# A change to a kernel

A Trainium2 kernel in raw Bass for eight cores. Each change is traced through the code before it is run; then its result is given, and at the end why.

## The inputs

From the reference program:

~~~python
kernel_name = 'mk_seq_postln_d1_jaxref_r8_d8bcbc'
_drawn_inputs = setup_inputs
def setup_inputs(seed: int=0):
    np.random.seed(seed)
    _w = jnp.asarray
    def _L0_attn_setup():
        import jax, jax.numpy as jnp
        import numpy as np
        NUM_HEADS = 16
        key = jax.random.key(seed)
        ks = jax.random.split(key, 5)
        B, S, D = (2, 256, 128)
        q = jax.random.normal(ks[0], (B, S, D), dtype=jnp.float32)
        k = jax.random.normal(ks[1], (B, S, D), dtype=jnp.float32)
        v = jax.random.normal(ks[2], (B, S, D), dtype=jnp.float32)
        in_w = jax.random.normal(ks[3], (3 * D, D), dtype=jnp.float32) * 0.02
        qkv_bias = jnp.zeros((3 * D,), dtype=jnp.float32)
        out_w = jax.random.normal(ks[4], (D, D), dtype=jnp.float32) * 0.02
        out_b = jnp.zeros((D,), dtype=jnp.float32)
        return {'q': q, 'k': k, 'v': v, 'in_w': in_w, 'qkv_bias': qkv_bias, 'out_w': out_w, 'out_b': out_b}
    _L0_attn_in = _L0_attn_setup()
    def _L0_ffn_setup():
        import jax, jax.numpy as jnp
        import numpy as np
        DIM = 128
        HIDDEN = 384
        SCALE = 1.0 / 127.0
        def _dequant(w_int, dtype):
            return w_int.astype(dtype) * jnp.asarray(SCALE, dtype)
        key = jax.random.key(seed)
        k_x, k_g, k_u, k_d = jax.random.split(key, 4)
        x = jax.random.normal(k_x, (4, 256, DIM), dtype=jnp.float32)
        w_gate = jax.random.randint(k_g, (HIDDEN, DIM), -127, 128, dtype=jnp.int32)
        w_up = jax.random.randint(k_u, (HIDDEN, DIM), -127, 128, dtype=jnp.int32)
        w_down = jax.random.randint(k_d, (DIM, HIDDEN), -127, 128, dtype=jnp.int32)
        return {'x': x, 'w_gate': w_gate, 'w_up': w_up, 'w_down': w_down}
    _L0_ffn_in = _L0_ffn_setup()
    _d = {'L0_attn_q': _L0_attn_in['q'], 'L0_attn_k': _L0_attn_in['k'], 'L0_attn_v': _L0_attn_in['v'], 'L0_attn_in_w': _L0_attn_in['in_w'], 'L0_attn_qkv_bias': _L0_attn_in['qkv_bias'], 'L0_attn_out_w': _L0_attn_in['out_w'], 'L0_attn_out_b': _L0_attn_in['out_b'], 'L0_ffn_w_gate': _L0_ffn_in['w_gate'], 'L0_ffn_w_up': _L0_ffn_in['w_up'], 'L0_ffn_w_down': _L0_ffn_in['w_down']}
    _x0 = _d['L0_attn_q']
    _d['L0_attn_q'] = jax.random.normal(jax.random.fold_in(jax.random.key(seed), 1), (8, 512, 128), dtype=_x0.dtype)
    del _x0
    return _d
def setup_inputs(seed=0):
    import zlib
    import numpy as np
    out = dict(_drawn_inputs(seed))
    spreads = {'L0_attn_qkv_bias': (0.0, 0.1), 'L0_attn_out_b': (0.0, 0.1)}
    factors = {'L0_attn_in_w': 8.0}
    for name, (base, spread) in spreads.items():
        noise = np.random.default_rng([zlib.crc32(name.encode()), seed]).standard_normal(out[name].shape)
        drawn = base * np.exp(spread * noise) if base else spread * noise
        out[name] = jnp.asarray(drawn.astype(out[name].dtype))
    for name, factor in factors.items():
        out[name] = (out[name] * factor).astype(out[name].dtype)
    return out
~~~

## The kernel

This version passes the check below. Parts that the changes do not touch are left out, as marked.

~~~python
from contextlib import ExitStack
import numpy as np
import concourse.bass as bass
from concourse import mybir
from concourse.bass_utils import run_bass_kernel_spmd
ALU = mybir.AluOpType
ACT = mybir.ActivationFunctionType
AX = mybir.AxisListType
F32 = mybir.dt.float32
BF16 = mybir.dt.bfloat16
I32 = mybir.dt.int32
NCORES = 8
P = 128
S = 512
D = 128
H = 16
HD = D // H
HID = 384
C = HID // P
J = 4
G = H // J
HALVES = 2
HALF = S // HALVES
NT = HALF // P
KT = S // P
UNITS = HALVES * G
TILES = NT * J
PAIRS = H // 2
SLOTS = 8
SHIFT_SLOTS = 2
Q_PART, K_PART = (0, 0, 0, 1, 1, 2), (0, 1, 2, 0, 1, 0)
Q_SLOT, K_SLOT = (2, 5, 7), (2, 3, 4)
PARTS = 3
HEAD_ROWS = HD * SLOTS
SHIFT_ROWS = 2 * TILES
OROWS = 32
BANKS = 3
LEAD, GROWTH = 12, 5
# ... lines 39 to 52 stand in the diff
    xT_in = nc.dram_tensor("xT_in", [P, S], F32, kind="ExternalInput").ap()
    later_in = nc.dram_tensor("later_in", [P, LATER], F32, kind="ExternalInput").ap()
    pick_in = nc.dram_tensor("pick_in", [P, 2, 2, PARTS, P], BF16, kind="ExternalInput").ap()
    ffn_in = nc.dram_tensor("ffn_in", [P, 3, HID], I32, kind="ExternalInput").ap()
    out = nc.dram_tensor("out", [S, D], F32, kind="ExternalOutput").ap()
    out_rows = out.rearrange("(h t p) d -> h p t d", h=HALVES, p=P)
    with ExitStack() as ctx:
        def sb(name, shape, dt=F32):
            return ctx.enter_context(nc.sbuf_tensor(name, shape, dt))
        def sem(name):
            return ctx.enter_context(nc.semaphore(name))
        first = sb("first", [P, FIRST])
        xT = sb("xT", [P, S])
        later = sb("later", [P, LATER])
        pick = sb("pick", [P, 2, 2, PARTS, P], BF16)
        w_int = sb("w_int", [P, 3, HID], I32)
        w_ffn = sb("w_ffn", [P, 3, HID])
        eps = sb("eps", [P, NT])
        minus_half = sb("minus_half", [P, NT])
        q_rest, k_rest = sb("q_rest", [P, S]), sb("k_rest", [P, S])
        q_parts, k_parts = sb("q_parts", [P, SLOTS, S], BF16), sb("k_parts", [P, SLOTS, S], BF16)
# ... lines 74 to 80 stand in the diff
        ident_bf = sb("ident_bf", [P, P], BF16)
        max_parts = sb("max_parts", [P, 2, 2, 2, TILES // 2], BF16)
        max_spread = sb("max_spread", [P, TILES // 2, P], BF16)
        shift_parts = sb("shift_parts", [SHIFT_ROWS, 2, P], BF16)
        probs = sb("probs", [P, 2, J, S])
        o_raw = sb("o_raw", [P, 2, HALF])
# ... lines 87 to 98 stand in the diff
        ps_o = ctx.enter_context(nc.psum_tensor("ps_o", [P, S], F32))
        ps_m = ctx.enter_context(nc.psum_tensor("ps_m", [P, S], F32))
        first_loaded, xT_loaded, later_loaded = sem("first_loaded"), sem("xT_loaded"), sem("later_loaded")
        pick_loaded = sem("pick_loaded")
        ffn_loaded = sem("ffn_loaded")
        warm_set = sem("warm_set")
        slots_set, ones_set, const_set = sem("slots_set"), sem("ones_set"), sem("const_set")
        q_made, k_made, v_made = sem("q_made"), sem("k_made"), sem("v_made")
        q_first, k_first = sem("q_first"), sem("k_first")
        q_rested, k_rested = sem("q_rested"), sem("k_rested")
        q_second, k_second = sem("q_second"), sem("k_second")
        q_split, k_split = sem("q_split"), sem("k_split")
        q_late_split, q_late_repeated = sem("q_late_split"), sem("q_late_repeated")
        q_repeated, k_repeated = sem("q_repeated"), sem("k_repeated")
        q_picked, k_picked = sem("q_picked"), sem("k_picked")
        q_stacked, k_stacked = sem("q_stacked"), [sem(f"k_stacked{p}") for p in range(2)]
        q_filled = [[sem(f"q_filled{half}_{p}") for p in range(PAIRS)] for half in range(HALVES)]
        k_filled = [sem(f"k_filled{p}") for p in range(PAIRS)]
        shift_filled = [sem(f"shift_filled{u}") for u in range(UNITS)]
        v_kept, v_filled = sem("v_kept"), sem("v_filled")
        w_scaled, x_bias_added = sem("w_scaled"), sem("x_bias_added")
        a_scored, a_reduced = sem("a_scored"), sem("a_reduced")
        max_split, shift_turned, shift_kept = sem("max_split"), sem("shift_turned"), sem("shift_kept")
        ident_made, spread_set = sem("ident_made"), sem("spread_set")
        b_scored, exp_done, pv_done = sem("b_scored"), sem("exp_done"), sem("pv_done")
        o_kept, o_turned, recip_made, o_rows_made = sem("o_kept"), sem("o_turned"), sem("recip_made"), sem("o_rows_made")
        rows_turned, rows_kept, out_made = sem("rows_turned"), sem("rows_kept"), sem("out_made")
        stats1, stats2, mv1, mv2 = sem("stats1"), sem("stats2"), sem("mv1"), sem("mv2")
        var1, var2, rstd1, rstd2 = sem("var1"), sem("var2"), sem("rstd1"), sem("rstd2")
        x1_made, x1T_made, x1T_kept = sem("x1_made"), sem("x1T_made"), sem("x1T_kept")
# ... lines 129 to 138 stand in the diff
            return (J * g + j) // 2, j % 2
        def scored_by(m):
            return min(UNITS * TILES, LEAD + m + min(m, GROWTH))
        block = ctx.enter_context(nc.Block())
        @block.sync
        def _(sp):
            sp.dma_start(first[:, :], first_in).then_inc(first_loaded, 16)
            sp.dma_start(pick[:, :, :, :, :], pick_in).then_inc(pick_loaded, 16)
            sp.dma_start(later[:, :], later_in).then_inc(later_loaded, 16)
# ... lines 148 to 152 left out
            def fill_k(p):
                sp.dma_start(k_stack[:, p, :], k_parts[2 * HD * p:2 * HD * (p + 1), :, :]).then_inc(k_filled[p], 16)
            def fill_shift(u):
                half, g = place(u)
                sp.wait_ge(shift_kept, u)
                sp.dma_start(q_stack[0:P:HEAD_ROWS // 2, half, g, :, :].rearrange("c j s -> c (j s)"),
                             shift_parts[:, u % 2, :]).then_inc(shift_filled[u], 16)
# ... lines 160 to 169 left out
            fill_shift(1)
            sp.wait_ge(q_late_repeated, 2)
            sp.wait_ge(q_late_split, 1)
            for g in range(G):
                fill_q(1, 2 * g)
                fill_q(1, 2 * g + 1)
                fill_shift(g + 2)
            fill_shift(2 * G - 2)
            for half in range(HALVES):
                sp.wait_ge(result_made, half + 1)
                sp.dma_start(out_rows[half], result[:, half, :, :]).then_inc(stored, 16)
            sp.wait_ge(stored, 16 * HALVES)
        @block.tensor
        def _(pe):
            pe.wait_ge(warm_set, 1)
            def keep_warm_in(bank, count):
                for _ in range(count):
                    pe.matmul(bank, warm[:, 0:P], warm[:, :], start=True, stop=True)
# ... lines 188 to 198 left out
            for part, ready in enumerate((k_first, k_second, k_split)):
                pe.wait_ge(ready, 2)
                for p in range(2):
                    last = pe.matmul(ps_a[:, 2 * p, :], pick[:, 1, p, part, :], k_parts[:, K_SLOT[part], :],
                                     start=(part == 0), stop=(part == PARTS - 1))
            last.then_inc(k_picked, 1)
            for ready in (q_first, q_second, q_split):
                pe.wait_ge(ready, 1)
            for p in range(2):
                for part in range(PARTS):
                    last = pe.matmul(ps_a[:, 1, cols[p]], pick[:, 0, p, part, :],
                                     q_parts[:, Q_SLOT[part], cols[0]],
                                     start=(part == 0), stop=(part == PARTS - 1))
            last.then_inc(q_picked, 1)
            pe.wait_ge(later_loaded, 16)
            for t in range(KT):
                last = pe.matmul(ps_m[:, t * P:(t + 1) * P], xT[:, t * P:(t + 1) * P], later[:, WV:WV + P],
                                 start=True, stop=True)
            last.then_inc(v_made, 1)
            def score_a(n):
                u, a = divmod(n, TILES)
                (half, g), (t, j) = place(u), divmod(a, J)
                p, hh = head(g, j)
                rows = slice(HEAD_ROWS * hh, HEAD_ROWS * (hh + 1))
# ... lines 223 to 229 left out
                if n >= BANKS:
                    pe.wait_ge(a_reduced, n - BANKS + 1)
                pe.matmul(ps_a[:, n % BANKS, :], q_stack[rows, half, g, j // 2, P * t:P * (t + 1)],
                          k_stack[rows, p, :], start=True, stop=True).then_inc(a_scored, 1)
            def score_b(m):
                u, b = divmod(m, TILES)
                (half, g), (kp, j) = place(u), divmod(b, J)
                p, hh = head(g, j)
                rows = slice(HEAD_ROWS * hh, HEAD_ROWS * (hh + 1))
                if b == 0:
                    pe.wait_ge(shift_filled[u], 2 if u in DIRECT else 16)
                if m >= BANKS:
                    pe.wait_ge(exp_done, m - BANKS + 1)
                else:
                    pe.wait_ge(*((k_rested, 1), (k_rested, 2), (q_rested, 1))[m])
                for i in range(2):
                    k0 = P * (2 * kp + i)
                    last = pe.matmul(ps_b[:, m % BANKS, HALF * i:HALF * (i + 1)], k_stack[rows, p, k0:k0 + P],
                                     q_stack[rows, half, g, j // 2, :], start=True, stop=True)
                last.then_inc(b_scored, 1)
            def weigh_values(u, kt):
                half, g = place(u)
                kp, i = divmod(kt, 2)
                if i == 0:
                    pe.wait_ge(exp_done, TILES * u + J * (kp + 1))
                if kt == 0:
                    pe.wait_ge(v_filled, g + 1)
                    if u == 0:
                        pe.wait_ge(q_rested, 2)
                    else:
                        pe.wait_ge(o_kept, u)
                for j in range(J):
                    last = pe.matmul(ps_o[OROWS * j:OROWS * (j + 1), 0:HALF], v_ones[:, g, kt, j, :],
# ... lines 263 to 268 stand in the diff
                if u in DIRECT:
                    for n in range(TILES // 2):
                        last = pe.matmul(ps_m[:, P * n:P * (n + 1)], max_spread[:, n, :], ident_bf[:, :],
                                         start=True, stop=True)
                else:
                    last = pe.matmul(ps_m[0:SHIFT_ROWS, 0:P], max_parts[:, u % 2, :, :, :]
                                     .rearrange("p h c n -> p (h c n)"), ident_bf[:, :], start=True, stop=True)
                last.then_inc(shift_turned, 1)
            def turn_outputs(u, free):
                pe.wait_ge(o_kept, u + 1)
                pe.wait_ge(*free)
# ... lines 280 to 326 stand in the diff
            for n in range(LEAD):
                score_a(n)
                if n == 0:
                    pe.wait_ge(q_rested, 1)
                if n < LEAD - 1:
                    keep_warm_in(ps_b[:, BANKS - 1, :], 1 if n else 2)
# ... lines 333 to 340 left out
            for m in range(UNITS * TILES):
                u, s = divmod(m, TILES)
                score_b(m)
                for n in range(scored_by(m), scored_by(m + 1)):
                    score_ahead(n)
                if s == 2 and u >= 1:
                    for kt in (2, 3):
                        weigh_values(u - 1, kt)
# ... lines 349 to 399 stand in the diff
            def second_part(rested, n, dst, src, done):
                act.wait_ge(rested, n + 1)
                act.copy(dst, src).then_inc(done, 1)
            cols = [slice(HALF * n, HALF * (n + 1)) for n in range(2)]
            bias_q, bias_k = first[:, BIAS_Q:BIAS_Q + 1], first[:, BIAS_K:BIAS_K + 1]
# ... lines 405 to 415 left out
            act.copy(q_stack[:, 0, 0, :, :].rearrange("p j s -> p (j s)"), ps_a[:, 1, :]).then_inc(q_stacked, 1)
            act.wait_ge(v_made, 1)
            act.copy(v_rows[:, :, :].rearrange("p t n -> p (t n)"), ps_m[:, :]).then_inc(v_kept, 1)
# ... lines 419 to 422 left out
            act.copy(q_parts[:, 6, cols[1]], q_parts[:, 5, cols[1]]).then_inc(q_late_repeated, 1)
            act.wait_ge(ffn_loaded, 16)
            for w, scale in enumerate((WEIGHT_SCALE, WEIGHT_SCALE, 0.5 * WEIGHT_SCALE)):
                act.mul(w_ffn[:, w, :], w_int[:, w, :], scale).then_inc(w_scaled, 1)
            def exponential(m):
                u, b = divmod(m, TILES)
                kp, j = divmod(b, J)
                act.wait_ge(b_scored, m + 1)
                if u >= 1:
                    act.wait_ge(pv_done, 2 * (u - 1) + kp + 1)
                act.activation(probs[:, kp, j, :], ps_b[:, m % BANKS, :], ACT.Exp, scale=SCORE_SCALE
                               ).then_inc(exp_done, 1)
            def keep_shift_rows(u, hh):
                half, g = place(u)
                row = HEAD_ROWS * hh
                act.wait_ge(shift_turned, u + 1)
                act.copy(q_stack[row:row + SHIFT_SLOTS, half, g, :, :].rearrange("c j s -> c (j s)"),
                         ps_m[row:row + SHIFT_SLOTS, :]).then_inc(shift_filled[u], 1)
            def keep_outputs(u):
                act.wait_ge(pv_done, 2 * u + 2)
# ... lines 443 to 460 stand in the diff
                u, s = divmod(m, TILES)
                exponential(m)
                if (u, s) == LAST_SHIFT:
                    keep_shift_rows(UNITS - 1, 0)
# ... lines 465 to 490 stand in the diff
            dve.memset(warm[:, :].bitcast(F32), 0.0).then_inc(warm_set, 1)
            for parts, word in ((q_parts, 0.0), (k_parts, TWO_ONES)):
                dve.memset(parts[:, 0:SHIFT_SLOTS, :].rearrange("p c s -> p (c s)").bitcast(F32), word
                           ).then_inc(slots_set, 1)
            cols = [slice(HALF * n, HALF * (n + 1)) for n in range(2)]
            bias_q, bias_k = first[:, BIAS_Q:BIAS_Q + 1], first[:, BIAS_K:BIAS_K + 1]
            def rest(part_made, n, rest_of, bank, bias, parts, done):
                dve.wait_ge(part_made, n + 1)
                dve.scalar_tensor_tensor(out=rest_of[:, cols[n]], in0=bank[:, 0:HALF], scalar=bias,
                                         in1=parts[:, 2, cols[n]], op0=ALU.add, op1=ALU.subtract).then_inc(done, 1)
# ... lines 501 to 505 left out
            def repeat(parts, to, part, columns, done):
                dve.tensor_copy(parts[:, to, columns], parts[:, part:part + 1, columns]
                                .to_broadcast(parts[:, to, columns].shape)).then_inc(done, 1)
# ... lines 509 to 521 left out
            def maxima(n):
# ... lines 523 to 525 left out
                at = NT * (j // 2) + t
                dve.tensor_reduce(neg_max[:, u % 2, j % 2, at:at + 1], ps_a[:, n % BANKS, :], AX.X, ALU.max,
                                  negate=True).then_inc(a_reduced, 1)
            def keep_shift(u):
                dve.wait_ge(shift_turned, u + 1)
                if u >= 3:
                    dve.wait_ge(shift_filled[u - 2], 16)
                dve.tensor_copy(shift_parts[:, u % 2, :], ps_m[0:SHIFT_ROWS, 0:P]).then_inc(shift_kept, 1)
            def keep_shift_rows(u, hh):
                half, g = place(u)
                row = HEAD_ROWS * hh
                dve.wait_ge(shift_turned, u + 1)
                dve.tensor_copy(q_stack[row:row + SHIFT_SLOTS, half, g, :, :].rearrange("c j s -> c (j s)"),
                                ps_m[row:row + SHIFT_SLOTS, :]).then_inc(shift_filled[u], 1)
            def sums_inverse(u):
                dve.wait_ge(o_turned, u + 1)
                turned = ps_m[:, 0:HALF].rearrange("p (t j r) -> p t j r", t=NT, j=J)
                dve.reciprocal(recip[:, u % 2, :, :], turned[:, :, :, HD]).then_inc(recip_made, 1)
            def finish_heads(u):
                half, g = place(u)
                turned = ps_m[:, 0:HALF].rearrange("p (t j r) -> p t j r", t=NT, j=J)
                dve.wait_ge(recip_made, u + 1)
                dve.tensor_tensor(o_rows[:, half, :, J * HD * g:J * HD * (g + 1)]
                                  .rearrange("p t (j d) -> p t j d", j=J), turned[:, :, :, 0:HD],
                                  recip[:, u % 2, :, :].rearrange("p t (j o) -> p t j o", o=1)
                                  .to_broadcast([P, NT, J, HD]), ALU.mult).then_inc(o_rows_made, 1)
            def statistics(half, made, y, norm, stats_done, mv_done):
                stats, mean_var = norm[:2]
                dve.wait_ge(made, half + 1)
                for t in range(NT):
                    dve.bn_stats(stats[:, half, t, :], y[t]).then_inc(stats_done, 1)
                for t in range(NT):
                    dve.wait_ge(stats_done, NT * half + t + 1)
                    last = dve.bn_aggr(mean_var[:, half, t, :], stats[:, half, t, :])
                last.then_inc(mv_done, 1)
            def inverse(norm, var_ready, done):
                _, _, std, rstd = norm
                dve.wait_ge(var_ready, 2)
                dve.reciprocal(rstd[:, 1, :], std[:, 1, :]).then_inc(done, 1)
            def normalize(half, dst, y, norm, rstd_ready, done):
                _, mean_var, _, rstd = norm
                dve.wait_ge(rstd_ready, half + 1)
                for t in range(NT):
# ... lines 569 to 587 stand in the diff
                    rest(q_first, 1, q_rest, ps_o, bias_q, q_parts, q_rested)
            for m in range(UNITS * TILES):
                u, s = divmod(m, TILES)
                for n in range(scored_by(m), scored_by(m + 1)):
                    maxima(n)
                    v, a = divmod(n - KEEP_AFTER, TILES)
                    if a == 0 and v > 1:
                        keep_shift(v - 1)
                if s == 7 and u >= 1:
                    sums_inverse(u - 1)
# ... lines 598 to 628 stand in the diff
            pool.wait_ge(q_rested, 2)
            pool.wait_ge(q_second, 2)
            pool.tensor_tensor(q_parts[:, Q_SLOT[2], HALF:2 * HALF], q_rest[:, HALF:2 * HALF], q_parts[:, Q_SLOT[1], HALF:2 * HALF],
                               ALU.subtract).then_inc(q_late_split, 1)
            pool.wait_ge(later_loaded, 16)
            pool.tensor_copy(ident_bf[:, :], ident).then_inc(ident_made, 1)
            pool.wait_ge(v_kept, 1)
            pool.wait_ge(ones_set, 1)
            for g in range(G):
                cols = slice(J * HD * g, J * HD * (g + 1))
                bias = later[:, V_BIAS:V_BIAS + P][:, cols].rearrange("p (o j d) -> p o j d", o=1, j=J)
                pool.tensor_tensor(v_ones[:, g, :, :, 0:HD], v_rows[:, :, cols].rearrange("p t (j d) -> p t j d", j=J),
                                   bias.to_broadcast([P, KT, J, HD]), ALU.add).then_inc(v_filled, 1)
# ... lines 642 to 644 left out
            def split_maxima(u):
# ... lines 646 to 650 left out
                pool.wait_ge(a_reduced, TILES * (u + 1))
                if u >= 2:
                    pool.wait_ge(shift_turned, u - 1)
# ... lines 654 to 656 left out
            def inverse_deviation(half, norm, mv_done, var_ready, ready):
                _, mean_var, var_eps, rstd = norm
                pool.wait_ge(mv_done, half + 1)
                pool.tensor_tensor(var_eps[:, half, :], mean_var[:, half, :, 1], eps[:, :], ALU.add
                                   ).then_inc(var_ready, 1)
                pool.wait_ge(var_ready, half + 1)
# ... lines 663 to 671 left out
def kernel(L0_attn_q, L0_attn_k, L0_attn_v, L0_attn_in_w, L0_attn_qkv_bias, L0_attn_out_w, L0_attn_out_b,
           L0_ffn_w_gate, L0_ffn_w_up, L0_ffn_w_down):
    x = np.asarray(L0_attn_q)
    in_w, qkv_bias = np.asarray(L0_attn_in_w), np.asarray(L0_attn_qkv_bias)
    ones = np.zeros((2, HD, SLOTS), np.float32)
    ones[:, :, 0:SHIFT_SLOTS] = 1.0
    pick = np.zeros((H, HD, 2, 2, PARTS, 2, HD, SLOTS), mybir.dt.np(BF16))
    for p in range(2):
        for hh in range(2):
            for d in range(HD):
                for slot in range(SLOTS - SHIFT_SLOTS):
                    for w, part in enumerate((Q_PART[slot], K_PART[slot])):
# ... lines 684 to 691 stand in the diff
    shared = {"first_in": np.ascontiguousarray(first), "later_in": np.ascontiguousarray(later),
              "ffn_in": np.ascontiguousarray(ffn), "pick_in": pick.reshape(P, 2, 2, PARTS, P)}
    in_maps = [{**shared, "xT_in": np.ascontiguousarray(x[c].T)} for c in range(NCORES)]
    res = run_bass_kernel_spmd(build_program(), in_maps, core_ids=list(range(NCORES)))
    return np.stack([res.results[c]["out"] for c in range(NCORES)])
~~~

## The check

Each version is built for the chip and then run in the instruction-level simulator with its race detector on. The run must end, and the outputs must be finite and agree with the reference within bounds. A version can fail by a data race, a semaphore race, a deadlock, NaN or inf, wrong values, a read of memory that it has not written, or a refusal by the build. The simulator fills memory that was never written with NaN and refuses most reads of bytes that still belong to an earlier tile.

## Change 1, to the kernel above

~~~diff
--- before.py
+++ after.py
@@ -39,14 +39,13 @@
 DIRECT = 0, UNITS - 1
 TURN_AFTER, KEEP_AFTER = 2, 1
 LAST_TURN, LAST_SHIFT = (UNITS - 2, 1), (UNITS - 2, 2)
-GATE_STEPS = ((UNITS - 2, 7), (UNITS - 1, 0), (UNITS - 1, 1))
-TANH_STEPS = ((UNITS - 1, 1), (UNITS - 1, 2), (UNITS - 1, 4))
 EPS = 1e-5
 WEIGHT_SCALE = 1.0 / 127.0
 SCORE_SCALE = 1.0 / float(HD) ** 0.5
 TWO_ONES = float(np.uint32(0x3F803F80).view(np.float32))
 WQ, WK, BIAS_Q, BIAS_K, ONES, FIRST = 0, P, 2 * P, 2 * P + 1, 2 * P + 2, 2 * P + 3
-WV, WO, V_BIAS, IDENT, O_BIAS, LATER = 0, P, 2 * P, 3 * P, 4 * P, 4 * P + 1
+WV, WO, WO_LAST, V_BIAS, IDENT, O_BIAS, LATER = 0, P, 2 * P, 3 * P, 4 * P, 5 * P, 5 * P + 1
+EARLY_ROWS = (G - 1) * J * HD
 def build_program():
     nc = bass.Bass("TRN2", target_bir_lowering=False)
     first_in = nc.dram_tensor("first_in", [P, FIRST], F32, kind="ExternalInput").ap()
@@ -74,7 +73,7 @@
         q_stack = sb("q_stack", [P, HALVES, G, 2, HALF], BF16)
         k_stack = sb("k_stack", [P, PAIRS, S], BF16)
         warm = sb("warm", [P, S], BF16)
-        primer = sb("primer", [P, 1])
+        primer = sb("primer", [P, 4])
         v_rows = sb("v_rows", [P, KT, P])
         v_ones = sb("v_ones", [P, G, KT, J, OROWS])
         neg_max = sb("neg_max", [P, 2, 2, TILES // 2])
@@ -87,12 +86,14 @@
         recip = sb("recip", [P, 2, NT, J])
         o_rows = sb("o_rows", [P, HALVES, NT, P])
         oT = sb("oT", [P, HALVES, HALF])
+        all_ones = sb("all_ones", [P, OROWS])
+        sums_recip, o_last = sb("sums_recip", [P, HALF]), sb("o_last", [P, HALF])
         xT_biased = sb("xT_biased", [P, S])
         x1, result = (sb(name, [P, HALVES, NT, P]) for name in ("x1", "result"))
         norm1, norm2 = ([sb(f"{name}{k}", [P, HALVES, NT, *width]) for name, width in
                          (("stats", (6,)), ("mean_var", (2,)), ("var_eps", ()), ("rstd", ()))] for k in (1, 2))
         x1T = sb("x1T", [P, HALVES, HALF])
-        tanh, gated = sb("tanh", [P, C, HALF]), sb("gated", [P, C, HALF])
+        tanh, gated = sb("tanh", [P, HALVES, C, HALF]), sb("gated", [P, HALVES, C, HALF])
         hidden = sb("hidden", [P, HALVES, C, HALF])
         ps_a = ctx.enter_context(nc.psum_tensor("ps_a", [P, BANKS, S], F32))
         ps_b = ctx.enter_context(nc.psum_tensor("ps_b", [P, BANKS, S], F32))
@@ -129,10 +130,15 @@
         gate_made, up_made, tanh_done = sem("gate_made"), sem("up_made"), sem("tanh_done")
         gated_done, hidden_done, down_made = sem("gated_done"), sem("hidden_done"), sem("down_made")
         result_made, stored = sem("result_made"), sem("stored")
+        last_sums, sums_inverted, o_last_made = sem("last_sums"), sem("sums_inverted"), sem("o_last_made")
+        all_ones_set, out_begun = sem("all_ones_set"), sem("out_begun")
         ident = later[:, IDENT:IDENT + P]
-        y1 = ((ps_a[:, 0, 0:P], ps_a[:, 1, 0:P]), (ps_m[:, 0:P], ps_o[:, 0:P]))
-        y2 = ps_a[:, 0, 0:P], ps_a[:, 1, 0:P]
-        up_banks = ps_o, ps_m, ps_a[:, 2, :]
+        ps_s = ps_a[:, 0, :]
+        y1 = (ps_a[:, 0, 0:P], ps_a[:, 1, 0:P]), (ps_b[:, 1, 0:P], ps_b[:, 2, 0:P])
+        y2 = (ps_a[:, 0, 0:P], ps_b[:, 0, 0:P]), (ps_b[:, 1, 0:P], ps_b[:, 2, 0:P])
+        x1T_banks = ps_a[:, 2, :], ps_m
+        gate_banks = (ps_a[:, 1, :], ps_a[:, 2, :], ps_o), (ps_b[:, 1, :], ps_b[:, 2, :], ps_m)
+        up_banks = tuple(bank[:, HALF:2 * HALF] for bank in gate_banks[0]), (ps_a[:, 1, :], ps_a[:, 2, :], ps_o)
         def place(u):
             return divmod(u, G)
         def head(g, j):
@@ -263,6 +269,18 @@
                                      probs[:, kp, j, HALF * i:HALF * (i + 1)], start=(kt == 0), stop=(kt == KT - 1))
                 if i == 1:
                     last.then_inc(pv_done, 1)
+            def sum_probs(kt):
+                kp, i = divmod(kt, 2)
+                if kt == 0:
+                    pe.wait_ge(all_ones_set, 1)
+                    pe.wait_ge(x1_made, 1)
+                if i == 0:
+                    pe.wait_ge(exp_done, TILES * (UNITS - 1) + J * (kp + 1))
+                for j in range(J):
+                    last = pe.matmul(ps_s[OROWS * j:OROWS * (j + 1), 0:HALF], all_ones[:, :],
+                                     probs[:, kp, j, HALF * i:HALF * (i + 1)], start=(kt == 0), stop=(kt == KT - 1))
+                if kt == KT - 1:
+                    last.then_inc(last_sums, 1)
             def turn_shift(u, free):
                 pe.wait_ge(max_split, 2 * u + 2)
                 pe.wait_ge(*free)
@@ -280,47 +298,60 @@
                 for t in range(NT):
                     last = pe.transpose(ps_m[:, t * P:(t + 1) * P], o_raw[:, u % 2, t * P:(t + 1) * P], ident)
                 last.then_inc(o_turned, 1)
-            def turn_rows(half, bank, free):
-                pe.wait_ge(o_rows_made, G * (half + 1))
+            def turn_rows(half, free):
+                pe.wait_ge(o_rows_made, G if half == 0 else UNITS - 1)
                 pe.wait_ge(*free)
-                for t in range(NT):
-                    last = pe.transpose(bank[:, t * P:(t + 1) * P], o_rows[:, half, t, :], ident)
+                rows = P if half == 0 else EARLY_ROWS
+                for t in range(NT):
+                    last = pe.transpose(ps_m[0:rows, t * P:(t + 1) * P], o_rows[:, half, t, 0:rows], ident)
                 last.then_inc(rows_turned, 1)
-            def residual_in(half, *free):
+            def residual_in(half, free):
                 pe.wait_ge(x_bias_added, 1)
-                for banks_free in free:
-                    pe.wait_ge(*banks_free)
+                pe.wait_ge(*free)
                 for t in range(NT):
                     at = HALF * half + P * t
                     pe.matmul(y1[half][t], xT_biased[:, at:at + P], ident, start=True, stop=False)
             def project_out(half):
                 pe.wait_ge(rows_kept, half + 1)
-                for t in range(NT):
-                    last = pe.matmul(y1[half][t], oT[:, half, t * P:(t + 1) * P],
-                                     later[:, WO:WO + P], start=False, stop=True)
+                rows = P if half == 0 else EARLY_ROWS
+                for t in range(NT):
+                    last = pe.matmul(y1[half][t], oT[0:rows, half, t * P:(t + 1) * P],
+                                     later[0:rows, WO:WO + P], start=False, stop=(half == 0))
+                if half == 0:
+                    last.then_inc(out_made, 1)
+            def project_last():
+                pe.wait_ge(o_last_made, 1)
+                for t in range(NT):
+                    last = pe.matmul(y1[1][t], o_last[:, t * P:(t + 1) * P], later[:, WO_LAST:WO_LAST + P],
+                                     start=False, stop=True)
                 last.then_inc(out_made, 1)
-            def turn_x1(half, bank, free):
+            def turn_x1(half, free):
                 pe.wait_ge(x1_made, half + 1)
                 pe.wait_ge(*free)
                 for t in range(NT):
-                    last = pe.transpose(bank[:, t * P:(t + 1) * P], x1[:, half, t, :], ident)
+                    last = pe.transpose(x1T_banks[half][:, t * P:(t + 1) * P], x1[:, half, t, :], ident)
                 last.then_inc(x1T_made, 1)
-            def gate(half, c, to):
+            def gate(half, c, *free):
                 pe.wait_ge(x1T_kept, half + 1)
                 pe.wait_ge(w_scaled, 3)
-                pe.matmul(to, w_ffn[:, 0, c * P:(c + 1) * P], x1T[:, half, :], start=True, stop=True
-                          ).then_inc(gate_made, 1)
-            def up(half, c, to):
-                pe.matmul(to, w_ffn[:, 1, c * P:(c + 1) * P], x1T[:, half, :], start=True, stop=True
-                          ).then_inc(up_made, 1)
-            def x1_in(half, free):
-                pe.wait_ge(*free)
-                for t in range(NT):
-                    pe.matmul(y2[t], x1T[:, half, t * P:(t + 1) * P], ident, start=True, stop=False)
+                for bank_free in free:
+                    pe.wait_ge(*bank_free)
+                pe.matmul(gate_banks[half][c][:, 0:HALF], w_ffn[:, 0, c * P:(c + 1) * P], x1T[:, half, :],
+                          start=True, stop=True).then_inc(gate_made, 1)
+            def up(half, c, *free):
+                for bank_free in free:
+                    pe.wait_ge(*bank_free)
+                pe.matmul(up_banks[half][c][:, 0:HALF], w_ffn[:, 1, c * P:(c + 1) * P], x1T[:, half, :],
+                          start=True, stop=True).then_inc(up_made, 1)
+            def x1_in(half, *free):
+                for banks_free in free:
+                    pe.wait_ge(*banks_free)
+                for t in range(NT):
+                    pe.matmul(y2[half][t], x1T[:, half, t * P:(t + 1) * P], ident, start=True, stop=False)
             def down(half, c):
                 pe.wait_ge(hidden_done, C * half + c + 1)
                 for t in range(NT):
-                    last = pe.matmul(y2[t], hidden[:, half, c, t * P:(t + 1) * P],
+                    last = pe.matmul(y2[half][t], hidden[:, half, c, t * P:(t + 1) * P],
                                      w_ffn[:, 2, c * P:(c + 1) * P], start=False, stop=(c == C - 1))
                 if c == C - 1:
                     last.then_inc(down_made, 1)
@@ -349,51 +380,55 @@
                 if (u, s) == LAST_TURN:
                     turn_shift(UNITS - 1, (o_rows_made, UNITS - 3))
                 if (u, s) == (G + 1, 3):
-                    turn_rows(0, ps_m, (shift_kept, u + 1))
+                    turn_rows(0, (shift_kept, u + 1))
                 if s == 6:
                     for kt in (0, 1):
                         weigh_values(u, kt)
                 if s == 6 and u >= 1:
                     turn_outputs(u - 1, (rows_kept, 1) if u == G + 1 else (shift_kept, u + 1)
                                  if u < G + 1 else (shift_filled[UNITS - 1], 2) if u == G + 2 else (o_rows_made, u - 1))
-                if (u, s) == (G + 1, 7):
+                if (u, s) == (G + 2, 0):
                     residual_in(0, (a_reduced, UNITS * TILES))
                     project_out(0)
-                if (u, s) == (G + 2, 5):
-                    turn_x1(0, ps_a[:, 2, :], (a_reduced, UNITS * TILES))
-                if (u, s) in GATE_STEPS:
-                    c = GATE_STEPS.index((u, s))
-                    gate(0, c, ps_a[:, c, 0:HALF])
-                    up(0, c, ps_a[:, c, HALF:2 * HALF])
-            pe.wait_ge(hidden_done, C)
-            keep_warm_in(ps_a[:, 2, :], 2)
-            for kt in (2, 3):
-                weigh_values(UNITS - 1, kt)
-            keep_warm_in(ps_a[:, 2, :], 3)
-            turn_outputs(UNITS - 1, (o_rows_made, UNITS - 1))
-            x1_in(0, (hidden_done, C))
-            for c in range(C - 1):
-                down(0, c)
-            turn_rows(1, ps_a[:, 2, :], (hidden_done, C))
-            residual_in(1, (o_rows_made, UNITS), (o_kept, UNITS))
+                if (u, s) == (G + 2, 4):
+                    turn_x1(0, (a_reduced, UNITS * TILES))
+                if (u, s) == (UNITS - 1, 6):
+                    sum_probs(0)
+                    sum_probs(1)
+                if (u, s) == (UNITS - 1, 7):
+                    turn_rows(1, (o_rows_made, UNITS - 1))
+            gate(0, 0)
+            residual_in(1, (exp_done, UNITS * TILES - 1))
             project_out(1)
-            down(0, C - 1)
-            pe.wait_ge(exp_done, UNITS * TILES)
-            keep_warm_in(ps_b[:, 0, :], 13)
-            turn_x1(1, ps_a[:, 2, :], (rows_kept, 2))
-            keep_warm_in(ps_b[:, 0, :], 2)
-            for c in range(C):
-                gate(1, c, ps_b[:, c, 0:HALF])
-            for c in range(C):
-                up(1, c, up_banks[c][:, 0:HALF])
-            x1_in(1, (result_made, 1))
+            sum_probs(2)
+            sum_probs(3)
+            weigh_values(UNITS - 1, 2)
+            weigh_values(UNITS - 1, 3)
+            gate(0, 1)
+            project_last()
+            up(0, 0, (tanh_done, 1))
+            up(0, 1, (tanh_done, 2))
+            gate(0, 2, (o_last_made, 1))
+            turn_x1(1, (rows_kept, 2))
+            x1_in(0, (exp_done, UNITS * TILES), (sums_inverted, 1))
+            down(0, 0)
+            gate(1, 0)
+            gate(1, 1)
+            gate(1, 2)
+            up(0, 2, (tanh_done, 3))
+            up(1, 0, (hidden_done, 1))
+            down(0, 1)
+            up(1, 1, (hidden_done, 2))
+            up(1, 2, (hidden_done, 3))
+            x1_in(1, (gated_done, C + 2))
+            down(0, 2)
             for c in range(C):
                 down(1, c)
         @block.scalar
         def _(act):
             act.dma_start(xT[:, :], xT_in).then_inc(xT_loaded, 16)
             act.wait_ge(warm_set, 1)
-            act.activation(primer[:, :], warm[:, 0:1], ACT.Exp)
+            act.activation(primer[:, 0:1], warm[:, 0:1], ACT.Exp)
             def first_part(made, n, dst, bank, bias, done):
                 act.wait_ge(made, n + 1)
                 act.activation(dst, bank[:, 0:HALF], ACT.Identity, bias=bias).then_inc(done, 1)
@@ -443,18 +478,16 @@
                 if u >= 2:
                     act.wait_ge(o_turned, u - 1)
                 act.copy(o_raw[:, u % 2, :], ps_o[:, 0:HALF]).then_inc(o_kept, 1)
-            def keep_rows(half, bank):
+            def keep_rows(half):
                 act.wait_ge(rows_turned, half + 1)
-                act.copy(oT[:, half, :], bank[:, 0:HALF]).then_inc(rows_kept, 1)
-            def keep_x1T(half, bank):
+                act.copy(oT[:, half, :], ps_m[:, 0:HALF]).then_inc(rows_kept, 1)
+            def keep_x1T(half):
                 act.wait_ge(x1T_made, half + 1)
-                act.copy(x1T[:, half, :], bank[:, 0:HALF]).then_inc(x1T_kept, 1)
-            def gate_tanh(half, c, bank):
-                n = C * half + c
-                act.wait_ge(*((gate_made, n + 1) if half else (up_made, n + 1)))
-                if half:
-                    act.wait_ge(gated_done, c + 1)
-                act.activation(tanh[:, c, :], bank[:, 0:HALF], ACT.Tanh, scale=0.5).then_inc(tanh_done, 1)
+                act.copy(x1T[:, half, :], x1T_banks[half][:, 0:HALF]).then_inc(x1T_kept, 1)
+            def gate_tanh(half, c):
+                act.wait_ge(gate_made, C * half + c + 1)
+                act.activation(tanh[:, half, c, :], gate_banks[half][c][:, 0:HALF], ACT.Tanh, scale=0.5
+                               ).then_inc(tanh_done, 1)
             keep_shift_rows(0, 0)
             keep_shift_rows(0, 1)
             for m in range(UNITS * TILES):
@@ -465,26 +498,23 @@
                 if s == 3 and u >= 1:
                     keep_outputs(u - 1)
                 if (u, s) == (G + 1, 3):
-                    keep_rows(0, ps_m)
+                    keep_rows(0)
                 if (u, s) == (G + 2, 5):
-                    keep_x1T(0, ps_a[:, 2, :])
-                if (u, s) in TANH_STEPS:
-                    c = TANH_STEPS.index((u, s))
-                    gate_tanh(0, c, ps_a[:, c, :])
+                    keep_x1T(0)
             def deviation(norm, mv_done, done):
                 _, mean_var, std, _ = norm
                 act.wait_ge(mv_done, 2)
                 act.activation(std[:, 1, :], mean_var[:, 1, :, 1], ACT.Sqrt, bias=eps[:, 0:1]).then_inc(done, 1)
-            keep_outputs(UNITS - 1)
+            gate_tanh(0, 0)
+            gate_tanh(0, 1)
             act.wait_ge(const_set, 2)
-            act.activation(primer[:, :], eps[:, 0:1], ACT.Sqrt)
-            keep_rows(1, ps_a[:, 2, :])
+            act.activation(primer[:, 1:2], eps[:, 0:1], ACT.Sqrt)
             deviation(norm1, mv1, var1)
-            act.activation(primer[:, :], eps[:, 0:1], ACT.Tanh)
-            keep_x1T(1, ps_a[:, 2, :])
+            act.activation(primer[:, 2:3], eps[:, 0:1], ACT.Tanh)
+            gate_tanh(0, 2)
             for c in range(C):
-                gate_tanh(1, c, ps_b[:, c, :])
-            act.activation(primer[:, :], eps[:, 0:1], ACT.Sqrt)
+                gate_tanh(1, c)
+            act.activation(primer[:, 3:4], eps[:, 0:1], ACT.Sqrt)
             deviation(norm2, mv2, var2)
         @block.vector
         def _(dve):
@@ -569,19 +599,36 @@
                     last = dve.tensor_scalar(dst[:, half, t, :], y[t], mean_var[:, half, t, 0:1],
                                              rstd[:, half, t:t + 1], ALU.subtract, ALU.mult)
                 last.then_inc(done, 1)
-            def gate_product(half, c, gates):
+            def invert_sums():
+                dve.wait_ge(last_sums, 1)
+                dve.reciprocal(sums_recip[:, :], ps_s[:, 0:HALF]).then_inc(sums_inverted, 1)
+            def finish_last():
+                dve.wait_ge(sums_inverted, 1)
+                dve.wait_ge(pv_done, 2 * UNITS)
+                dve.tensor_tensor(o_last[:, :], ps_o[:, 0:HALF], sums_recip[:, :], ALU.mult).then_inc(o_last_made, 1)
+            def keep_rows(half):
+                dve.wait_ge(rows_turned, half + 1)
+                dve.tensor_copy(oT[0:EARLY_ROWS, half, :], ps_m[0:EARLY_ROWS, 0:HALF]).then_inc(rows_kept, 1)
+            def keep_x1T(half):
+                dve.wait_ge(x1T_made, half + 1)
+                dve.tensor_copy(x1T[:, half, :], x1T_banks[half][:, 0:HALF]).then_inc(x1T_kept, 1)
+            def gate_product(half, c):
                 dve.wait_ge(tanh_done, C * half + c + 1)
-                dve.scalar_tensor_tensor(out=gated[:, c, :], in0=tanh[:, c, :], scalar=1.0,
-                                         in1=gates, op0=ALU.add, op1=ALU.mult).then_inc(gated_done, 1)
-            def hidden_product(half, c, ups):
+                if half == 0:
+                    dve.wait_ge(up_made, c + 1)
+                dve.scalar_tensor_tensor(out=gated[:, half, c, :], in0=tanh[:, half, c, :], scalar=1.0,
+                                         in1=gate_banks[half][c][:, 0:HALF], op0=ALU.add, op1=ALU.mult
+                                         ).then_inc(gated_done, 1)
+            def hidden_product(half, c):
                 n = C * half + c
                 dve.wait_ge(gated_done, n + 1)
                 dve.wait_ge(up_made, n + 1)
-                dve.tensor_tensor(hidden[:, half, c, :], gated[:, c, :], ups, ALU.mult).then_inc(hidden_done, 1)
+                dve.tensor_tensor(hidden[:, half, c, :], gated[:, half, c, :], up_banks[half][c][:, 0:HALF], ALU.mult
+                                  ).then_inc(hidden_done, 1)
             def statistics_1(half):
                 statistics(half, out_made, y1[half], norm1, stats1, mv1)
             def statistics_2(half):
-                statistics(half, down_made, y2, norm2, stats2, mv2)
+                statistics(half, down_made, y2[half], norm2, stats2, mv2)
             for n in range(LEAD):
                 maxima(n)
                 if n == 0:
@@ -598,31 +645,36 @@
                     finish_heads(u - 1)
                 if (u, s) == LAST_SHIFT:
                     keep_shift_rows(UNITS - 1, 1)
-                if (u, s) == (G + 1, 7):
+                if (u, s) == (G + 2, 0):
                     statistics_1(0)
-                if (u, s) == (G + 2, 2):
+                if (u, s) == (G + 2, 3):
                     normalize(0, x1, y1[0], norm1, rstd1, x1_made)
-                if (u, s) in TANH_STEPS:
-                    c = TANH_STEPS.index((u, s))
-                    gate_product(0, c, ps_a[:, c, 0:HALF])
-                    hidden_product(0, c, ps_a[:, c, HALF:2 * HALF])
-            sums_inverse(UNITS - 1)
-            finish_heads(UNITS - 1)
+            keep_rows(1)
+            invert_sums()
+            finish_last()
             statistics_1(1)
-            statistics_2(0)
+            gate_product(0, 0)
             inverse(norm1, var1, rstd1)
             normalize(1, x1, y1[1], norm1, rstd1, x1_made)
-            normalize(0, result, y2, norm2, rstd2, result_made)
+            hidden_product(0, 0)
+            keep_x1T(1)
+            gate_product(0, 1)
+            hidden_product(0, 1)
+            gate_product(0, 2)
+            hidden_product(0, 2)
             for c in range(C):
-                gate_product(1, c, ps_b[:, c, 0:HALF])
+                gate_product(1, c)
             for c in range(C):
-                hidden_product(1, c, up_banks[c][:, 0:HALF])
+                hidden_product(1, c)
+            statistics_2(0)
             statistics_2(1)
+            normalize(0, result, y2[0], norm2, rstd2, result_made)
             inverse(norm2, var2, rstd2)
-            normalize(1, result, y2, norm2, rstd2, result_made)
+            normalize(1, result, y2[1], norm2, rstd2, result_made)
         @block.gpsimd
         def _(pool):
             pool.memset(v_ones[:, :, :, :, :], 1.0).then_inc(ones_set, 1)
+            pool.memset(all_ones[:, :], 1.0).then_inc(all_ones_set, 1)
             pool.memset(minus_half[:, :], -0.5).then_inc(const_set, 1)
             pool.memset(eps[:, :], EPS).then_inc(const_set, 1)
             pool.memset(max_spread[:, :, :].rearrange("p n r -> p (n r)").bitcast(F32), 0.0).then_inc(spread_set, 1)
@@ -684,8 +736,12 @@
                         pick[2 * p + hh, d, w, p, part, hh, d, SHIFT_SLOTS + slot] = 1.0
     first = np.concatenate([in_w[0:D].T, in_w[D:2 * D].T, qkv_bias[0:D, None], qkv_bias[D:2 * D, None],
                             ones.reshape(P, 1)], axis=1)
+    out_w = np.asarray(L0_attn_out_w).T
+    wo_last = np.zeros((J, OROWS, D), np.float32)
+    wo_last[:, 0:HD] = out_w[EARLY_ROWS:].reshape(J, HD, D)
+    wo_last = wo_last.reshape(P, D)
     later = np.concatenate([
-        in_w[2 * D:].T, np.asarray(L0_attn_out_w).T, np.broadcast_to(qkv_bias[2 * D:], (P, D)),
+        in_w[2 * D:].T, out_w, wo_last, np.broadcast_to(qkv_bias[2 * D:], (P, D)),
         np.eye(P, dtype=np.float32), np.asarray(L0_attn_out_b)[:, None]], axis=1)
     w_down = np.asarray(L0_ffn_w_down).T.reshape(C, P, D).transpose(1, 0, 2).reshape(P, HID)
     ffn = np.stack([np.asarray(L0_ffn_w_gate).T, np.asarray(L0_ffn_w_up).T, w_down], axis=1)
~~~

### Trace

1. Hunks in order.
 - Constants: `GATE_STEPS` and `TANH_STEPS` go; `WO_LAST` enters `later`, now 5P+1 wide; `EARLY_ROWS` = 3·4·8 = 96.
 - Buffers: `primer` is 4 wide; `all_ones`, `sums_recip` and `o_last` are new; `tanh` and `gated` get a half axis.
 - Semaphores and banks: five new semaphores; `ps_s` = ps_a bank 0; new maps for y1, y2, x1T, gate and up.
 - PE: `sum_probs`, 96-row `turn_rows(1)`, split `project_out(1)`/`project_last`, and a new tail order.
 - ACT: `keep_outputs(7)`, `keep_rows(1)` and `keep_x1T(1)` leave; the tanh steps move to the tail.
 - DVE: inversion of sums, `finish_last`, two keeps, and a new tail order in which both `statistics_2` calls precede `normalize(0, result, ...)`.
 - Pool: memset of `all_ones`. Host: `wo_last`.

2. Host layout. The concatenation is in_w (0), out_w (P), wo_last (2P), bias (3P), eye (4P), out_b (5P), which matches the constants. `out_w[96:]` is (32,128), reshaped to (4,8,128) and placed in rows 32j..32j+7. Rows 32j+8..32j+31 of `ps_o` hold finite sums, since `v_ones` was set to 1.0, and they meet zero weights. `all_ones` gives every row 32j..32j+31 the sum for head j. The arithmetic closes.

3. Space. Growth is 6 KiB for `tanh` and `gated`, 2 KiB for `sums_recip` and `o_last`, 0.5 KiB for `later`, and 140 bytes for `all_ones` and `primer`. That is small. PSUM still holds 3+3+1+1 = 8 banks.

4. First half. `residual_in(0)` at m=48 waits for `a_reduced` 64; scored_by(47) = 64, so all scoring was issued earlier. `project_out(0)` needs `rows_kept` 1, from ACT at (5,3). DVE takes statistics at (6,0) and normalizes at (6,3); PE turns x1 at (6,4) into ps_a bank 2; ACT keeps it at (6,5). No cycle.

5. Can `sum_probs(0)` overwrite y1[0] in ps_a bank 0? It waits on `x1_made` 1, which follows the normalizing reads. Its accumulation has starts only at kt=0, one quadrant per j. Between kt=1 and kt=2 the PE writes ps_m, ps_a bank 1 and ps_b banks 1 and 2, never ps_a bank 0. The zero-region rule therefore leaves the partial sums intact.

6. 96 rows. `turn_rows(1)` waits for `o_rows_made` 7, from DVE's `finish_heads(6)` at (7,7), which needs `o_turned` 7 from PE at (7,6). Units 4, 5 and 6 wrote columns 0:96. DVE copies `ps_m[0:EARLY_ROWS, ...]` to `oT[0:EARLY_ROWS, 1]`, and `project_out(1)` reads only those rows. No unwritten byte is read.

7. ps_b reuse. `residual_in(1, (exp_done, 63))` writes banks 1 and 2, last used by m=61 and m=62, whose exponentials are covered by 63. m=63 uses bank 0, which `x1_in(0)` takes only at `exp_done` 64. `ps_s` is released there by `sums_inverted` 1. Closed.

8. `rows_kept` and `x1T_kept` now have two incrementing engines. Can DVE's increment meet the wait for 1? DVE's `keep_rows(1)` needs `rows_turned` 2, and PE issues that after its own wait for `rows_kept` 1. DVE's `keep_x1T(1)` needs `x1T_made` 2, made after PE passed `gate(0, 0)`'s wait for `x1T_kept` 1. Both counts are causally ordered.

9. Tail by hand. `gate(0,0)` and `gate(0,1)` give tanh 1 and 2; `up(0,0)` and `up(0,1)` write the same banks only after `tanh_done` 1 and 2; DVE's `gate_product(0, c)` waits for `up_made`, so no PE/DVE collision arises. `gate(0,2)` in ps_o waits for `o_last_made`. `turn_x1(1)` needs `x1_made` 2; DVE reaches it through `gate_product(0,0)` (up_made 1, already issued) and var1. `down(0,0)` needs `hidden_done` 1, next on DVE. `gate(1,*)` wait for `x1T_kept` 2, which releases ps_m and follows the y1[1] reads in ps_b 1 and 2. `up(0,2)` waits for tanh 3; ACT reaches it after `deviation(norm1)`. `up(1,0..2)` wait for hidden 1, 2, 3, the last readers of ps_a 1, ps_a 2 and ps_o. `x1_in(1, (gated_done, 5))` follows gate products (1,0) and (1,1), the last readers of ps_b 1 and 2. `down(0,2)` and `down(1,c)` then follow. No cycle and no bank conflict.

10. DVE operands. `finish_last`, the gate products and the hidden products each take one PSUM input and one SBUF input. Legal.

11. The norm semaphores have several incrementers. Pool's `inverse_deviation` has `pool.wait_ge(mv_done, half + 1)`, then `tensor_tensor(var_eps...).then_inc(var_ready, 1)`, then `pool.wait_ge(var_ready, half + 1)`. ACT's `deviation` has `act.wait_ge(mv_done, 2)` and an activation into `std[:, 1, :]` with `.then_inc(done, 1)`. DVE's `inverse` waits for `var_ready` 2 and handles half 1 alone, so the count is one from Pool for half 0 and one from ACT for half 1. The Pool calls themselves are left out, but that count fixes their role.

12. For norm1, can ACT's increment of var1 come before Pool's? ACT needs mv1 = 2, from `statistics_1(1)` in the tail. DVE had already passed `normalize(0, x1, ...)`, with `dve.wait_ge(rstd_ready, half + 1)`, at (6,3). rstd1 = 1 comes from Pool after its own wait on var1. Ordered.

13. For norm2, the old tail had `statistics_2(0)`, then `normalize(0, result, ...)` with its wait for rstd2 1, then `statistics_2(1)`. That put Pool's var2 wait before mv2 = 2. The new tail is `statistics_2(0)`, `statistics_2(1)`, `normalize(0, result, ...)`. Is another chain left from Pool's var2 wait to mv2 = 2? `statistics_2(1)` waits on `down_made` 2 and its own stats2 counts. `down_made` 2 comes from PE through `hidden_done` 4..6 and `gated_done` 5, all DVE, ACT and PE products. x1_in(1) no longer waits for `result_made` 1. None names rstd2, var2 or result.

14. Follow it: mv2 goes to 1, and Pool may begin its add. DVE goes on to mv2 = 2 with no regard to Pool; ACT finishes its Sqrt and raises var2. If Pool's add has not completed, var2 = 1 came from ACT and Pool's `wait_ge(var_ready, 1)` passes on it. Its next work on `var_eps[:, 0, :]` may then precede the add's completion. The Trainium skill's GPSIMD page says consecutive Pool instructions are not a barrier between cores, so that wait carries weight. Usual timing favours Pool, yet nothing orders the two increments against the wait.

15. rstd2 itself: DVE's own increment follows `normalize(0)`, which waited for Pool's. That one is sound.

16. Weighing: banks, shapes, values and progress all close. The one fault is var2, where ACT's and Pool's increments are unordered and either can meet Pool's wait for 1. It is a property of the dependency graph, so a detector working on order should report it even when the numbers come out right. The forecast is a semaphore race on var2.

Verdict before the run: it fails with a semaphore race (chance of passing: 10 in 100).

### Result

The version failed with a semaphore race.

~~~text
SemaphoreRace: Activation (I-1093) increments semaphore 187:var2 from 1 to 2 and is not ordered after Pool (I-1448)'s wait for it >= 1, which can be met by Pool (I-1447) (incremented it to 1) and also by this update: on hardware the wait may pass after either.
~~~

## Trying a fix

Step 14: 187:var2 goes from 1 to 2 by ACT's Sqrt (I-1093), unordered with Pool's wait (I-1448), meant for Pool's add (I-1447). ACT needs an edge behind that wait; `rstd2` at 1 supplies it and leaves the changed DVE order intact.

~~~diff
--- before.py
+++ after.py
@@ -516,4 +516,5 @@
                 gate_tanh(1, c)
             act.activation(primer[:, 3:4], eps[:, 0:1], ACT.Sqrt)
+            act.wait_ge(rstd2, 1)
             deviation(norm2, mv2, var2)
         @block.vector
~~~

Pool likely raises `rstd2` to 1 after its wait on `var2`, so ACT's increment then follows that wait. DVE raises `rstd2` to 2 only after `var2` reaches 2, hence after ACT's new wait, so neither count is ambiguous. Pool needs only `mv2` at 1 and its own add, so no cycle forms. `var1` is already ordered by `normalize(0, x1, ...)`. The remaining risk is another fault that the first message hid. Chance of passing: 88 in 100.

The patched version passed the check.

The run confirms that the wait on `rstd2` removes the race on var2 and that no other fault shows. It cures the fault; it was not run on a chip. That Pool raises `rstd2` after its wait was a guess at left-out lines, which the pass supports. The patch gives up the overlap of ACT's last Sqrt with Pool's work for half 0. The `var1` pair needs no mending: `normalize(0, x1, ...)` already orders it.

## Why change 1 failed

The rule is the detector's: an increment that a wait for at least a count did not count, but that can also meet it, must be ordered after that wait, or after the increments that it counted. Activation's increment was ordered after neither.

Before the change, DVE ran `normalize(0, result, y2, norm2, rstd2, result_made)`, with its wait for `rstd2`, ahead of `statistics_2(1)`. `x1_in(1, (result_made, 1))` gave the same order through PE.

Harm on a chip is unclear. An early pass lets Pool's next instruction go before the add is known to be complete, but that instruction is left out, and the GPSIMD page's hazard concerns partitions that a different core wrote.

The trace in hindsight. The forecast before the run was right, by the right cause. Steps 13 and 14 decided it.

Step 5 is false in "the PE writes ps_m, ps_a bank 1 and ps_b banks 1 and 2": `score_b(63)` also comes between kt=1 and kt=2 and writes ps_b bank 63 % 3 = 0. Its conclusion about ps_a bank 0 stands.

Step 14 overreaches in "so that wait carries weight": the page's warning is for partitions that a different core wrote, which the printed lines do not show. Steps 12 to 15 rested on Pool's left-out lines after the wait. The first message settled only the pair on var2; the pass of the patched version shows that the check finds nothing else in the tail.

To carry over. When a tail is reordered, list every semaphore that two engines raise and, for each wait for the lower count, find the chain that holds the other engine's increment behind that wait, or behind the increments that the wait counts. Here the chain ran through a DVE wait (`rstd2`) and a PE wait (`result_made`) that the reordering moved and removed.
